# A change to a kernel

A Trainium2 kernel in Tile for eight cores. Each change is traced through the code before it is run; then its result is given, and at the end why.

## The inputs

From the reference program:

~~~python
kernel_name = 'mk_adaln_d1_jaxref_r4_e1c3d7'
~~~

The reference program's inputs, by name, type and shape, before any split over the cores:

~~~text
L0_attn_X: bfloat16 [4, 1024, 512]
L0_attn_Wq: bfloat16 [512, 512]
L0_attn_bq: bfloat16 [512]
L0_attn_Wk: bfloat16 [512, 512]
L0_attn_bk: bfloat16 [512]
L0_attn_Wv: bfloat16 [512, 512]
L0_attn_bv: bfloat16 [512]
L0_attn_Wo: bfloat16 [512, 512]
L0_attn_bo: bfloat16 [512]
L0_ffn_gate_w: bfloat16 [512, 64]
L0_ffn_bias: bfloat16 [64]
L0_ffn_w_gate: bfloat16 [64, 512, 192]
L0_ffn_w_up: bfloat16 [64, 512, 192]
L0_ffn_w_down: bfloat16 [64, 192, 512]
L0_ffn_ws_gate: bfloat16 [512, 192]
L0_ffn_ws_up: bfloat16 [512, 192]
L0_ffn_ws_down: bfloat16 [192, 512]
L0_c: bfloat16 [4, 512]
L0_wmod: bfloat16 [512, 3072]
~~~

## The kernel

This version passes the check below. Parts that the changes do not touch are left out, as marked.

~~~python
import numpy as np
import ml_dtypes
from concourse import mybir, bass
F32 = mybir.dt.float32
BF = mybir.dt.bfloat16
F16 = mybir.dt.float16
I32 = mybir.dt.int32
U32 = mybir.dt.uint32
ACT = mybir.ActivationFunctionType
OP = mybir.AluOpType
AX = mybir.AxisListType
GRP = [list(range(8))]
ALL8 = ("core_a", "core_b", "hbm")
def input_shard_spec():
    return {
        "L0_attn_X": (("core_a", "core_b"), None, None),
        "L0_attn_Wq": ("hbm", None),
        "L0_attn_Wk": ("hbm", None),
        "L0_attn_Wv": ("hbm", None),
        "L0_attn_bq": ("hbm",),
        "L0_attn_bk": ("hbm",),
        "L0_attn_bv": ("hbm",),
# ... lines 23 to 26 left out
    }
from concourse.libnrt import CoreAddress, get_dma_mask_from_physical, logical_to_physical_core_id
def exchange(tc, out, in_, rearrange=None, repeat=None):
    with tc.collective(replica_groups=GRP, shared_outs=[out], sems=1) as cc:
        (recv,) = cc.sems
        n = cc.remote_dma_broadcast_einops(out, in_, remote_sem=recv, rearrange=rearrange, repeat=repeat)
        cc.wait_inc(recv, n, acquire=[out])
def kernel(tc, ins, outs):
# ... lines 35 to 41 left out
    def const(pool, name, arr, dt, eng=None):
        npdt = {F32: np.float32, BF: bfnp, F16: np.float16}[dt]
        t = nc.inline_tensor(np.ascontiguousarray(arr.astype(npdt)), name="c_" + name)
        s = pool.tile(list(arr.shape), dt, name=name)
        (eng or nc.sync).dma_start(s[:], t[:])
        return s
    import contextlib
    import itertools
    with contextlib.ExitStack() as st:
        keep = st.enter_context(tc.sbuf_pool(name="keep", bufs=1))
        ps = st.enter_context(tc.psum_pool(name="ps", bufs=2))
        dram = st.enter_context(tc.tile_pool(name="dram", bufs=1, space=bass.MemoryType.DRAM))
        def psm():
            return ps.tile([128, 512], F32, name="sm", bufs=3)
        modb = keep.tile([128, 4, 2048], F32, name="modb")
        x_all = keep.tile([128, 8, 512], BF, name="x_all")
        WoT = keep.tile([128, 4, 512], BF, name="WoT")
        o_ab = keep.tile([128, 2, 8, 256], BF, name="o_ab")
# ... lines 60 to 67 left out
        mh = keep.tile([128, 8], F32, name="mh")
        nc.vector.memset(mh[:], -0.5)
        wz = p0.tile([128, 512], BF, name="wz")
        nc.vector.memset(wz[:], 0.0)
        dmy2 = p0.tile([128, 8], F32, name="dmy2")
        nc.scalar.activation(dmy2[:], mh[:], ACT.Exp)
        c_sb = p0.tile([4, 512], BF, name="c_sb")
        nc.sync.dma_start(c_sb[:], g["c"][:, :])
        qi = np.arange(128)
        NEG = -1e30
# ... lines 78 to 80 left out
        x_sb = p00.tile([128, 8, 512], BF, name="x_sb")
        xr = g["X"][0].rearrange("(t p) d -> p t d", p=128)
        nc.sync.dma_start(x_sb[:, 0:2], xr[:, 0:2])
        wm = p00.tile([128, 4, 384], BF, name="wm")
# ... lines 85 to 88 left out
        for nm in ("Wk", "Wq", "Wv"):
            w_sb[nm] = p00.tile([128, 2, 512], BF, name=nm + "s")
            nc.sync.dma_start(w_sb[nm][:], g[nm][:, :].rearrange("(o p) d -> p o d", p=128))
        bqk = p0.tile([128, 2, 2], BF, name="bqk")
# ... lines 93 to 95 left out
        if_ = keep.tile([128, 128], F32, name="if_")
        ih = keep.tile([128, 128], F16, name="ih")
        nc.gpsimd.tensor_copy(if_[:], ib)
        nc.gpsimd.tensor_copy(ih[:], ib)
        dmy = p0.tile([128, 8], F32, name="dmy")
        nc.gpsimd.memset(dmy[:], 1.0)
        nc.gpsimd.tensor_tensor(dmy[:], dmy[:], mh[:], OP.pow)
        warm = ps.tile([128, 512], F32, name="tr", bufs=1)
# ... lines 104 to 107 left out
        pt = ps.tile([128, 4, 4], BF, name="sm", bufs=3)
        for i in range(4):
            nc.tensor.transpose(pt[:, i, :], c_sb[:, i * 128:i * 128 + 128], ib[0:4, 0:4])
        cT = p0.tile([128, 16], F32, name="cT")
        nc.vector.tensor_copy(cT[:], pt[:].rearrange("p k b -> p (k b)"))
        e0 = p0.tile([128, 16], F32, name="e0")
        nc.scalar.activation(e0[:], cT[:], ACT.Exp, scale=-1.0)
# ... lines 115 to 117 left out
        sT = p0.tile([128, 2, 16], BF, name="sT")
# ... lines 119 to 125 left out
        mod_mine = p0.tile([128, 12], F32, name="mod_mine")
        nc.vector.tensor_copy(mod_mine[:], pm[:, 0:12])
        modT = p0.tile([128, 8, 12], F32, name="modT")
        exchange(tc, modT[:], mod_mine[:], repeat="R p f -> S p R f")
        mv = modT[:].rearrange("p r f -> p (r f)").rearrange("p (c b) -> p c b", b=4)
        sc1 = p0.tile([128, 8, 5], F32, name="sc1")
        nc.vector.memset(sc1[:], 0.0)
        nc.vector.tensor_copy(sc1[:, :, 0:4], mv[:, 0:8, :])
        scb = p0.tile([128, 8, 1], F32, name="scb")
        nc.vector.tensor_copy(scb[:], sc1[:, :, bass.ds(my_b, 1)])
        nc.vector.tensor_scalar(scb[:, 4:8, :], scb[:, 4:8, :], 1.0, None, op0=OP.add)
        sah = p0.tile([128, 4, 2], BF, name="sah")
        nc.vector.tensor_copy(sah[:, :, 0:1], scb[:, 0:4, :])
        nc.vector.tensor_tensor(sah[:, :, 1:2], scb[:, 0:4, :], sah[:, :, 0:1], OP.subtract)
        mf = keep.tile([128, 4, 4, 4], F32, name="mf")
        t0 = p0.tile([128, 4, 4], F32, name="t0")
# ... lines 142 to 149 left out
        pf = ps.tile([128, 512], F32, name="tr", bufs=1)
        nc.tensor.transpose(pf[0:64, 0:128], mf[:].rearrange("p s b k -> p (s b k)"), if_[:])
        mfT = p0.tile([64, 128], F32, name="mfT")
        nc.vector.tensor_copy(mfT[:], pf[0:64, 0:128])
        moddram = dram.tile([4, 4, 512], F32, name="moddram")
# ... lines 155 to 163 left out
        for nm in ("Wk", "Wq", "Wv"):
            wt = p0.tile([128, 4, 256], BF, name=nm + "T")
            pt = ps.tile([128, 4, 256], BF, name="sm", bufs=3)
            for k in range(4):
                for o in range(2):
                    nc.tensor.transpose(pt[:, k, o * 128:o * 128 + 128], w_sb[nm][:, o, k * 128:k * 128 + 128], ib)
            nc.scalar.copy(wt[:], pt[:])
            wT[nm] = wt
        st6 = p0.tile([128, 8, 6], F32, name="st6")
        mvr = p0.tile([128, 8, 2], F32, name="mvr")
        rstd = p0.tile([128, 8], F32, name="rstd")
        nmr = p0.tile([128, 8], F32, name="nmr")
        hhi = [p0.tile([128, 4, 512], F16, name=f"hhi{n}") for n in range(2)]
        hlo = [p0.tile([128, 4, 512], F16, name=f"hlo{n}") for n in range(2)]
        xn = [p00.tile([128, 512], F32, name="xn", bufs=8) for t in range(8)]
        for n in range(2):
            for t in range(4 * n, 4 * n + 4):
                nc.vector.bn_stats(st6[:, t, :], x_sb[:, t, :])
                nc.vector.bn_aggr(mvr[:, t, :], st6[:, t, :])
            ts = slice(4 * n, 4 * n + 4)
            nc.vector.tensor_scalar(rstd[:, ts], mvr[:, ts, 1], 1e-5, None, op0=OP.add)
            nc.gpsimd.tensor_tensor(rstd[:, ts], rstd[:, ts], mh[:, ts], OP.pow)
            nc.vector.scalar_tensor_tensor(nmr[:, ts], mvr[:, ts, 0], -1.0, rstd[:, ts], OP.mult, OP.mult)
            for t in range(4 * n, 4 * n + 4):
                if t % 2:
                    nc.vector.tensor_scalar(xn[t][:], x_sb[:, t, :], rstd[:, t:t + 1], nmr[:, t:t + 1], op0=OP.mult, op1=OP.add)
                else:
                    nc.scalar.activation(xn[t][:], x_sb[:, t, :], ACT.Identity, scale=rstd[:, t:t + 1], bias=nmr[:, t:t + 1])
            for k in range(4):
                if k % 2 == 0:
                    ptw = ps.tile([128, 2, 512], F32, name="big", bufs=2)
                pt = ptw[:, k % 2, :]
                for t in range(4):
                    nc.tensor.transpose(pt[:, t * 128:t * 128 + 128], xn[4 * n + t][:, k * 128:k * 128 + 128], if_[:])
                nc.scalar.activation(hhi[n][:, k, :], pt, ACT.Identity, scale=scb[:, 4 + k, :])
                nc.vector.scalar_tensor_tensor(hlo[n][:, k, :], pt, scb[:, 4 + k, :], hhi[n][:, k, :], OP.mult, OP.subtract)
        sc = float(32.0 ** -0.25)
        pb = psm()
        for qk, nm in ((0, "Wq"), (1, "Wk")):
            for o in range(2):
                for k in range(4):
                    nc.tensor.matmul(pb[:, (qk * 2 + o) * 2:(qk * 2 + o) * 2 + 2], wT[nm][:, k, o * 128:o * 128 + 128], sah[:, k, :], start=k == 0, stop=k == 3, skip_group_check=True)
        bqs = p0.tile([128, 2, 2], F32, name="bqs")
        nc.vector.tensor_reduce(bqs[:].rearrange("p a b -> p (a b)"), pb[:, 0:8].rearrange("p (a b) -> p a b", b=2), axis=AX.X, op=OP.add)
        nc.vector.tensor_tensor(bqs[:], bqs[:], bqk[:], OP.add)
        nc.vector.tensor_scalar(bqs[:], bqs[:], sc, None, op0=OP.mult)
        sar = p0.tile([128, 4, 2, 128], BF, name="sar")
        for k in range(4):
            nc.gpsimd.tensor_copy(sar[:, k], sah[:, k, :].unsqueeze(2).to_broadcast([128, 2, 128]))
        o_mine = [p1.tile([128, 8, 256], BF, name="o_mine")] * 2
        QS = [p1.tile([128, 4, 1024], F16, name=f"QS{o}") for o in range(2)]
        KS = [p1.tile([128, 4, 1024], F16, name=f"KS{o}") for o in range(2)]
        qn = [p0.tile([128, 1024], F16, name=f"qn{o}") for o in range(2)]
        kn = [p0.tile([128, 1024], F16, name=f"kn{o}") for o in range(2)]
        V = p1.tile([128, 8, 8, 65], F16, name="V")
        ql = [p0.tile([128, 1024], F16, name=f"ql{i}") for i in range(4)]
        one_d = nc.inline_tensor(np.concatenate([np.ones((1, 4096), np.float16), np.zeros((63, 4096), np.float16)]), name="c_one")
        def proj(o, qk, n):
            nm, nat = (("Wq", qn), ("Wk", kn))[qk]
            pq = psm()
            for i in range(8):
                src = hhi[n] if i < 4 else hlo[n]
                nc.tensor.matmul(pq[:], wT[nm][:, i % 4, o * 128:o * 128 + 128], src[:, i % 4, :], start=i == 0, stop=i == 7)
            sl_ = slice(n * 512, n * 512 + 512)
            nc.scalar.activation(nat[o][:, sl_], pq[:], ACT.Identity, scale=sc, bias=bqs[:, qk, o:o + 1])
            q32 = w2.tile([128, 512], F32, name="q32")
            nc.scalar.activation(q32[:], pq[:], ACT.Identity, scale=sc, bias=bqs[:, qk, o:o + 1])
            nc.gpsimd.tensor_tensor(ql[o * 2 + qk][:, sl_], q32[:], nat[o][:, sl_], OP.subtract)
        def stack(o, qk):
            S, nat = ((QS, qn), (KS, kn))[qk]
            lo = ql[o * 2 + qk]
            dh = dram.tile([128, 1024], F16, name=f"dh{o}{qk}")
            dl = dram.tile([128, 1024], F16, name=f"dl{o}{qk}")
            nc.sync.dma_start(dh[:], nat[o][:])
            nc.sync.dma_start(dl[:], lo[:])
            for j, src in enumerate((dh, dl, dh) if qk == 0 else (dh, dh, dl)):
                nc.sync.dma_start(S[o][j * 32:j * 32 + 32, :, :], src[:].rearrange("(h p) f -> p h f", h=4))
        proj(0, 1, 0)
        proj(0, 0, 0)
        nc.gpsimd.memset(V[:, :, :, 32:33], 1.0)
        s00.close()
        patx = contextlib.ExitStack()
        pa_ = patx.enter_context(tc.sbuf_pool(name="pat", bufs=2))
        CHB = [[(0, 512, 512)], [(1, 512, 512)], [(2, 512, 512)], [(3, 512, 512)], [(4, 512, 512)], [(5, 640, 384), (7, 896, 128)]]
        CHA = [[(0, 0, 512)], [(1, 128, 384), (3, 384, 128)], [(2, 256, 256), (6, 768, 256)]]
        ous = [pa_.tile([128, 8, 65], F32, name=f"ou{h}", bufs=1) for h in range(2)]
        for t in ous:
            nc.gpsimd.memset(t[:, 7, 33:65], 0.0)
        def row_max(p, order):
            o, pr = p // 2, p % 2
            for qh in order:
                full = o in stacked
                mx = pa_.tile([128, 2, 4, 2], F32, name=f"mxt{qh}")
                for i in range(4 * qh, 4 * qh + 4):
                    W = 128 * (i + 1)
                    for c0 in range(0, W, 512):
                        w = min(512, W - c0)
                        pp = ps.tile([128, 2, 512], F32, name="big", bufs=2)
                        for h in range(2):
                            r0 = 64 * pr + 32 * h
                            if full:
                                lhs, rhs = QS[o][:, 2 * pr + h, i * 128:i * 128 + 128], KS[o][:, 2 * pr + h, c0:c0 + w]
                            else:
                                lhs, rhs = qn[o][r0:r0 + 32, i * 128:i * 128 + 128], kn[o][r0:r0 + 32, c0:c0 + w]
                            nc.tensor.matmul(pp[:, h, 0:w], lhs, rhs, start=True, stop=True, skip_group_check=True)
                        if c0 + w == W:
                            for h in range(2):
                                nc.tensor.matmul(pp[:, h, w - 128:w], ib, mS, start=False, stop=True, skip_group_check=True)
                        nc.vector.tensor_reduce(mx[:, :, i % 4, c0 // 512], pp[:, :, 0:w], axis=AX.X, op=OP.max)
                        yield 0.07 + 2 * w / 960, mx[0:1, 0, i % 4, c0 // 512:c0 // 512 + 1]
                mneg = pa_.tile([128, 8], F32, name="mneg")
                if qh == 0:
                    nc.vector.tensor_scalar(mneg[:], mx[:].rearrange("p h i c -> p (h i) c")[:, :, 0], -1.0, None, op0=OP.mult)
                else:
                    nc.vector.tensor_reduce(mneg[:], mx[:].rearrange("p h i c -> p (h i) c"), axis=AX.X, op=OP.max, negate=True)
                pp = ps.tile([8, 128], F32, name="tr", bufs=1)
                nc.tensor.transpose(pp[0:8, 0:128], mneg[:], if_[:])
                mr = pa_.tile([8, 128], F16, name="mr")
                nc.scalar.copy(mr[:], pp[0:8, 0:128])
                maxed.add((p, qh))
                for h in range(2):
                    nc.scalar.dma_start(QS[o][96:97, 2 * pr + h, qh * 512:qh * 512 + 512], mr[4 * h:4 * h + 4, :])
        stacked = set()
        maxed = set()
        WAIT = object()
        PTs, loc = {}, {}
        def chunks(p, hh):
            o, pr = p // 2, p % 2
            hd = 2 * pr + hh
            PTs[p, hh] = PT = pa_.tile([128, 9, 512], F16, name="PT", bufs=3)
            for gi, grp in enumerate(CHB + CHA):
                while (p, 1 if gi < 6 else 0) not in maxed:
                    yield WAIT
                pp = psm()
                c0 = 0
                for j, q0, w in grp:
                    nc.tensor.matmul(pp[:, c0:c0 + w], KS[o][:, hd, j * 128:j * 128 + 128], QS[o][:, hd, q0:q0 + w],
                                     start=c0 == 0, stop=True, skip_group_check=True)
                    if q0 == j * 128:
                        nc.tensor.matmul(pp[:, c0:c0 + 128], ib, mT, start=False, stop=True, skip_group_check=True)
                    for q in range(q0, q0 + w, 128):
                        loc[(j, q // 128)] = (gi, c0 + q - q0)
                    c0 += w
                nc.scalar.activation(PT[:, gi, :], pp[:], ACT.Exp)
                yield 0.3
        def pv(p, hh):
            o, pr = p // 2, p % 2
            PT = PTs[p, hh]
            po = psm()
            for i in range(8):
                for j in range(i + 1):
                    gi, q0 = loc[(j, i)]
                    lhs, vv, c = PT[:, gi, q0:q0 + 128], V[:, j, p * 2 + hh, :], i * 65
                    if i < 7:
                        nc.tensor.matmul(po[:, c:c + 65], lhs, vv, start=j == 0, stop=j == i, skip_group_check=True)
                    else:
                        nc.tensor.matmul(po[:, c:c + 33], lhs, vv[:, 0:33], start=j == 0, stop=False, skip_group_check=True)
                        nc.tensor.matmul(po[:, c:c + 32], lhs, vv[:, 33:65], start=False, stop=j == i, skip_group_check=True)
                if i % 2:
                    yield (0.1, 0.2, 0.35, 0.55)[i // 2]
            eng = nc.vector if p == 3 or (p, hh) == (1, 1) else nc.gpsimd
            ou = ous[hh]
            nc.scalar.copy(ou[:].rearrange("p i d -> p (i d)")[:, 0:488], po[:, 0:488])
            rc = pa_.tile([128, 8, 1], F32, name="rc")
            nc.vector.reciprocal(rc[:], ou[:, :, 32:33])
            os_ = pa_.tile([128, 8, 32], F32, name="os_")
            nc.vector.tensor_tensor(os_[:], ou[:, :, 0:32], ou[:, :, 33:65], OP.add)
            c0 = pr * 64 + hh * 32
            nc.vector.tensor_tensor(o_mine[o][:, :, c0:c0 + 32], os_[:], rc[:].to_broadcast([128, 8, 32]), OP.mult)
            o32 = pa_.tile([128, 8, 32], F32, name="o32", bufs=1)
            eng.tensor_tensor(o32[:], os_[:], rc[:].to_broadcast([128, 8, 32]), OP.mult)
            eng.tensor_tensor(o_mine[o][:, :, 128 + c0:160 + c0], o32[:], o_mine[o][:, :, c0:c0 + 32], OP.subtract)
        def step(p, hh, prev):
            m, q = chunks(p, hh), pv(*prev) if prev else iter(())
            for i, v in enumerate(m):
                yield v
                if v is not WAIT and i >= 1:
                    w = next(q, None)
                    if w is not None:
                        yield w
            yield from q
        loads = []
        def gated(src):
            if loads:
                dst, el, dr = loads.pop(0)
                nc.gpsimd.tensor_copy(el, src)
                nc.gpsimd.dma_start(dst, dr)
        steps = [0]
        def weave(main, fill, alpha):
            budget = 0.0
            for d, src in main:
                steps[0] += 1
                if steps[0] > 26:
                    gated(src)
                budget += d * alpha
                while budget > 0.0:
                    c = next(fill, None)
                    if c is None:
                        return
                    if c is WAIT:
                        budget = min(budget, 0.0)
                        break
                    budget -= c
        def vproj():
            pbv = psm()
            for i in range(8):
                nc.tensor.matmul(pbv[:, 0:256], sar[:, i % 4, i // 4, :], wT["Wv"][:, i % 4, :], start=i == 0, stop=i == 7)
            bv2 = p0.tile([128, 256], F32, name="bv2")
            nc.vector.tensor_tensor(bv2[:], pbv[:, 0:256], bv_b[:], OP.add)
            yield 1.0
            for t in range(8):
                pv = psm()
                for i in range(8):
                    src = hhi[t // 4] if i < 4 else hlo[t // 4]
                    nc.tensor.matmul(pv[:, 0:256], src[:, i % 4, (t % 4) * 128:(t % 4) * 128 + 128], wT["Wv"][:, i % 4, :], start=i == 0, stop=i == 7)
                v32 = w2.tile([128, 256], F32, name="v32")
                vh = v32[:].rearrange("p (h d) -> p h d", h=8)
                nc.vector.tensor_tensor(v32[:], pv[:, 0:256], bv2[:], OP.add)
                nc.scalar.copy(V[:, t, :, 0:32], vh)
                nc.gpsimd.tensor_tensor(V[:, t, :, 33:65], vh, V[:, t, :, 0:32], OP.subtract)
                yield 0.53
        def fill0():
            proj(0, 1, 1)
            yield 0.1
            proj(0, 0, 1)
            yield 3.6
            stack(0, 1)
            stack(0, 0)
            stacked.add(0)
            yield from vproj()
            for n in range(2):
                for qk in (1, 0):
                    proj(1, qk, n)
                    yield 2.1
            stack(1, 1)
            stack(1, 0)
            stacked.add(1)
        def maxes():
            for p in range(4):
                yield from row_max(p, (0, 1) if p == 0 else (1, 0))
        for o in range(2):
            nc.sync.dma_start(KS[o][96:128, :, :], one_d[0:32, :])
            nc.sync.dma_start(QS[o][96:128, :, :], one_d[32:64, :])
        bv_b = p0.tile([128, 256], BF, name="bv_b")
        nc.sync.dma_start(bv_b[:], g["bv"][:].unsqueeze(0).to_broadcast([128, 256]))
        main = maxes()
        weave(main, fill0(), 0.8)
        s0.close()
        pw = st.enter_context(tc.sbuf_pool(name="pw", bufs=1, side="right"))
        wg = pw.tile([128, 8, 4, 192], BF, name="wg")
        wu = pw.tile([128, 8, 4, 192], BF, name="wu")
        wd = pw.tile([96, 8, 2, 512], BF, name="wd")
        sg = pw.tile([128, 4, 192], BF, name="sg")
        su = pw.tile([128, 4, 192], BF, name="su")
        sd = pw.tile([96, 2, 512], BF, name="sd")
# ... lines 419 to 433 left out
        dm_e = pad((ae_e[:, None] == np.tile(ar(8), 8)[None, :]) * 1.0)
        dm_a = pad((ae_a[:, None] == np.repeat(ar(12), 8)[None, :]) * 1.0)
        cf = const(pw, "cf", np.concatenate([np.tile(rst.reshape(1, 256), (128, 1)),
                                             np.tile(kbase.reshape(1, 64), (128, 1)), dm_e, dm_a], axis=1), F32)
# ... lines 438 to 444 left out
        gw = keep.tile([128, 4, 64], BF, name="gw")
        bo_b = keep.tile([128, 512], BF, name="bo_b")
        eb_b = keep.tile([128, 64], BF, name="eb_b")
# ... lines 448 to 451 left out
        gwf = keep.tile([128, 4, 64], F32, name="gwf")
        nc.gpsimd.tensor_copy(gwf[:], gw[:])
        ones32 = pat2.tile([128, 128], F32, name="ones32")
        nc.gpsimd.memset(ones32[:], 1.0)
        gp = pat2.tile([128, 4, 4, 64], F32, name="gp")
        gs = pat2.tile([128, 512], F32, name="gs")
        Gh = pw.tile([128, 4, 4, 64], F16, name="Gh")
        Gl = pw.tile([128, 4, 4, 64], F16, name="Gl")
        lgc = pw.tile([128, 2, 4, 64], F32, name="lgc")
        def prep_gp():
            for i, sec in ((1, 1), (0, 2)):
                for b in range(4):
                    nc.gpsimd.tensor_tensor(gp[:, :, b], gwf[:], mf[:, sec, b, :].unsqueeze(2).to_broadcast([128, 4, 64]), OP.mult)
                gk = gp[:].rearrange("p k b e -> p k (b e)")
                if i == 0:
                    nc.gpsimd.tensor_copy(Gh[:], gp[:])
                    nc.gpsimd.tensor_tensor(Gl[:], gp[:], Gh[:], OP.subtract)
                nc.gpsimd.tensor_tensor(gk[:, 0:2], gk[:, 0:2], gk[:, 2:4], OP.add)
                nc.gpsimd.tensor_tensor(gs[:, i * 256:i * 256 + 256], gk[:, 0], gk[:, 1], OP.add)
                yield 0.1
        def prep_router():
            pc = ps.tile([128, 512], F32, name="tr", bufs=1)
            nc.tensor.matmul(pc[:], ones32[:], gs[:], start=True, stop=True)
            nc.vector.tensor_copy(lgc[:].rearrange("p i b e -> p (i b e)"), pc[:])
            yield 1.0
        def zipped(main, side, skip, rate):
            acc = 0.0
            for i, v in enumerate(main):
                yield v
                acc += rate if i >= skip else 0.0
                if acc >= 1.0:
                    acc -= 1.0
                    w = next(side, None)
                    if w is not None:
                        yield w
            yield from side
        nc.sync.dma_start(bo_b[:], g["bo"][:].unsqueeze(0).to_broadcast([128, 512]))
        nc.sync.dma_start(eb_b[:], g["bias"][:].unsqueeze(0).to_broadcast([128, 64]))
        xg = pw.tile([128, 4, 512], F32, name="xg")
        pas = []
        oTs = {}
        def wo_t(b, tag):
            pt = ps.tile([128, 4, 128], BF, name=tag, bufs={"tr": 1, "sm": 3}[tag])
            for k in range(4):
                nc.tensor.transpose(pt[:, k, :], o_all[0][:, 2 * b + k % 2, (k // 2) * 128:(k // 2) * 128 + 128], ib)
            oTs[b] = pw.tile([128, 4, 128], BF, name="oTa", bufs=3)
            nc.scalar.copy(oTs[b][:], pt[:])
        def wo_m(b):
            if b % 2 == 0:
                pas.append(ps.tile([128, 2, 512], F32, name="big", bufs=2))
            for k in range(4):
                nc.tensor.matmul(pas[b // 2][:, b % 2, :], oTs[b][:, k, :], WoT[:, 2 * (k % 2), :], start=k == 0, stop=False, skip_group_check=True)
                if k % 2:
                    yield 0.5
        def half_wo():
            for b in range(3):
                wo_t(b, "sm")
            yield from wo_m(0)
            wo_t(3, "sm")
            for b in range(1, 4):
                yield from wo_m(b)
        def prep_wot():
            for kk in range(2):
                pt = ps.tile([128, 2, 512], BF, name="sm", bufs=3)
                for k in range(2):
                    for o in range(4):
                        nc.tensor.transpose(pt[:, k, o * 128:o * 128 + 128], wo_sb[:, o, (kk * 2 + k) * 128:(kk * 2 + k) * 128 + 128], ib)
                nc.vector.tensor_copy(WoT[:, kk * 2:kk * 2 + 2, :], pt[:])
                yield 0.6
        def prep_xg():
            for b in range(4):
                nc.vector.tensor_tensor(xg[:, b, :], bo_b[:], modb[:, b, 0:512], OP.mult)
                nc.vector.tensor_tensor(xg[:, b, :], xg[:, b, :], x_all[:, 2 * b, :], OP.add)
                yield 0.1
        def fill1():
            prev = None
            for p in range(2):
                for hh in range(2):
                    yield from step(p, hh, prev)
                    prev = (p, hh)
            yield from step(2, 0, prev)
            exchange(tc, o_all[0], o_mine[0][:], rearrange="R p S f -> S p R f")
            yield from zipped(step(2, 1, (2, 0)), itertools.chain(prep_wot(), prep_gp(), prep_xg()), 1, 0.6)
            order = tc.manual_schedule(engines={mybir.EngineType.PE, mybir.EngineType.DVE, mybir.EngineType.Activation})
            order.__enter__()
            yield from zipped(itertools.chain(step(3, 0, (2, 1)), step(3, 1, (3, 0)), pv(3, 1)), prep_router(), 16, 1.0)
            exchange(tc, o_all[1], o_mine[1][:], rearrange="R p S f -> S p R f")
            yield from half_wo()
            order.__exit__(None, None, None)
        fill = fill1()
        weave(main, fill, 0.8)
        while loads:
            dst, el, dr = loads.pop(0)
            nc.gpsimd.dma_start(dst, dr)
        for _ in fill:
            pass
        patx.close()
        s1.close()
        p2 = st.enter_context(tc.sbuf_pool(name="ph2", bufs=1, reuse_waits="tile"))
        v2 = st.enter_context(tc.sbuf_pool(name="v2", bufs=2, reuse_waits="tile"))
        Gts = [p2.tile([128, 6, 512], BF, name=f"Gt{i}") for i in range(3)]
        dmy3 = p2.tile([128, 8], F32, name="dmy3")
        nc.scalar.activation(dmy3[:], mh[:], ACT.Sigmoid)
        x1 = xg
        h2T = p2.tile([128, 4, 4, 128], F16, name="h2T")
        sum1 = p2.tile([128, 4], F32, name="sum1")
        ssq = p2.tile([128, 4], F32, name="ssq")
        nmn = p2.tile([128, 4], F32, name="nmn")
        rs2 = p2.tile([128, 4], F32, name="rs2")
        nm2 = p2.tile([128, 4], F32, name="nm2")
        h2d = dram.tile([4, 8, 128, 512], F16, name="h2d")
        cum = p2.tile([128, 256], F32, name="cum")
        lgp = ps.tile([128, 256], F32, name="tr", bufs=1)
        A = {}
        lgf = sb_ = p2.tile([128, 4, 64], F32, name="sb_")
        bas = tmp = p2.tile([128, 4, 64], F32, name="tmp")
        def s1(b):
            pt = ps.tile([128, 4, 128], BF, name="sm", bufs=3)
            for k in range(4):
                nc.tensor.transpose(pt[:, k, :], o_all[1][:, 2 * b + k % 2, (k // 2) * 128:(k // 2) * 128 + 128], ib)
            A["oT", b] = oT = v2.tile([128, 4, 128], BF, name="oT")
            (nc.vector.tensor_copy if b % 2 else nc.scalar.copy)(oT[:], pt[:])
        def sM(b):
            A["pa", b] = pa = pas[b // 2][:, b % 2, :]
            for k in range(4):
                nc.tensor.matmul(pa, A["oT", b][:, k, :], WoT[:, 2 * (k % 2) + 1, :], start=False, stop=k == 3, skip_group_check=True)
        def sA(b):
            A["xn", b] = t1 = v2.tile([128, 512], F32, name="x2n", bufs=4)
            nc.vector.tensor_tensor(t1[:], A["pa", b], modb[:, b, 0:512], OP.mult)
            c = slice(b, b + 1)
            nc.vector.scalar_tensor_tensor(x1[:, b, :], t1[:], 1.0, xg[:, b, :], OP.mult, OP.add, accum_out=sum1[:, c])
            nc.vector.tensor_scalar(nmn[:, c], sum1[:, c], -1.0 / 512.0, None, op0=OP.mult)
            nc.scalar.activation(t1[:], x1[:, b, :], ACT.Square, bias=nmn[:, c], accum_out=ssq[:, c])
        def sB(b):
            c = slice(b, b + 1)
            nc.vector.tensor_scalar(rs2[:, c], ssq[:, c], 1.0 / 512.0, 1e-5, op0=OP.mult, op1=OP.add)
            nc.gpsimd.tensor_tensor(rs2[:, c], rs2[:, c], mh[:, c], OP.pow)
            nc.gpsimd.tensor_tensor(nm2[:, c], nmn[:, c], rs2[:, c], OP.mult)
        def sT(b):
            A["pt", b] = pt = ps.tile([128, 512], F32, name="sm", bufs=3)
            for k in range(4):
                nc.tensor.transpose(pt[:, k * 128:k * 128 + 128], x1[:, b, k * 128:k * 128 + 128], if_[:])
            A["hi", b] = hi = v2.tile([128, 512], F16, name="xb", bufs=4)
            nc.scalar.copy(hi[:], pt[:])
        def sL(b):
            A["lo", b] = lo = v2.tile([128, 512], F16, name="xb", bufs=4)
            nc.vector.tensor_tensor(lo[:], A["pt", b][:], A["hi", b][:], OP.subtract)
        def sG(b, part):
            for k in range(4):
                w = A[part, b][:, k * 128:k * 128 + 128]
                for q, G in enumerate((Gh, Gl) if part == "hi" else (Gh,)):
                    nc.tensor.matmul(lgp[:, b * 64:b * 64 + 64], w, G[:, k, b, :], start=part == "hi" and k == 0 and q == 0, stop=part == "lo" and k == 3, skip_group_check=True)
        def sX(b):
            nc.scalar.activation(A["xn", b][:], x1[:, b, :], ACT.Identity, scale=rs2[:, b:b + 1], bias=nm2[:, b:b + 1])
        def sF(b):
            nc.vector.scalar_tensor_tensor(bas[:, b, :], lgc[:, 0, b, :], nm2[:, b:b + 1], lgc[:, 1, b, :], OP.mult, OP.add)
            nc.vector.scalar_tensor_tensor(lgf[:, b, :], lgp[:, b * 64:b * 64 + 64], rs2[:, b:b + 1], bas[:, b, :], OP.mult, OP.add)
        def sm(b):
            hm = A["xn", b]
            nc.gpsimd.tensor_tensor(hm[:], hm[:], modb[:, b, 1024:1536], OP.mult)
        def sh(b):
            A["h2", b] = h2 = v2.tile([128, 512], F16, name="h2", bufs=4)
            nc.gpsimd.tensor_tensor(h2[:], A["xn", b][:], modb[:, b, 512:1024], OP.add)
        def s5(b):
            share(b, h2d[b], A["h2", b][:], repeat="R p f -> S R p f")
        def share(i, dst, src, **kw):
            n = cc.remote_dma_broadcast_einops(dst, src, remote_sem=cc.sems[i], **kw)
            cc.wait_inc(cc.sems[i], n, acquire=[dst])
        sa_ = p2.tile([96, 2, 512], BF, name="sa_")
        pgs = {}
        def h2_t(b):
            pt = ps.tile([128, 4, 128], F16, name="sm", bufs=3)
            for k in range(4):
                nc.tensor.transpose(pt[:, k, :], A["h2", b][:, k * 128:k * 128 + 128], ih[:])
            nc.scalar.copy(h2T[:, :, b, :], pt[:])
        def shared(f, u, half):
            if f not in pgs:
                pgs[f] = ps.tile([128, 1024], F32, name="big", bufs=2)
            w, c = (sg, su)[u], u * 512 + half * 256
            for k in range(4):
                nc.tensor.matmul(pgs[f][0:96, c:c + 256], w[:, k, f * 96:f * 96 + 96], h2T[:, k, 2 * half:2 * half + 2].rearrange("p b t -> p (b t)"),
                                 start=k == 0, stop=k == 3, skip_group_check=True)
        sgm = p2.tile([128, 4, 64], F32, name="sgm")
        selR = p2.tile([128, 8, 8, 4], BF, name="selR")
        codeR = p2.tile([128, 8, 8, 4], F32, name="codeR")
        Yd = dram.tile([8, 8, 96, 512], BF, name="Yd")
        selv_r, code_r = selR[:].rearrange("p c e b -> p c (e b)"), codeR[:].rearrange("p c e b -> p c (e b)")
        second = contextlib.ExitStack()
        cc = second.enter_context(tc.collective(replica_groups=GRP, shared_outs=[h2d[b] for b in range(4)] + [selv_r, code_r] + [Yd[q] for q in range(8)], sems=14))
        order = tc.manual_schedule(engines={mybir.EngineType.PE, mybir.EngineType.DVE, mybir.EngineType.Activation, mybir.EngineType.Pool})
        order.__enter__()
        s1(0)
        s1(1)
        s1(2)
        sM(0)
        sM(1)
        s1(3)
        sM(2)
        sA(0)
        sT(0)
        sM(3)
        sA(1)
        sB(0)
        sT(1)
        sG(0, "hi")
        sL(0)
        sX(0)
        sA(2)
        sB(1)
        sG(0, "lo")
        sT(2)
        sG(1, "hi")
        sL(1)
        sm(0)
        sX(1)
        sA(3)
        sB(2)
        sG(1, "lo")
        sT(3)
        sG(2, "hi")
        sL(2)
        sh(0)
        s5(0)
        sF(0)
        sB(3)
        sG(2, "lo")
        sG(3, "hi")
        sL(3)
        sG(3, "lo")
        sm(1)
        sh(1)
        s5(1)
        sF(1)
        sF(2)
        sX(2)
        sF(3)
        nc.scalar.activation(sgm[:], lgf[:], ACT.Sigmoid)
        sX(3)
        sm(2)
        sh(2)
        nc.vector.tensor_tensor(sb_[:], sgm[:], eb_b[:].unsqueeze(1).to_broadcast([128, 4, 64]), OP.add)
        gsv = sb_[:].rearrange("p b (g e) -> p (b g) e", e=8)
        H = p2.tile([128, 32, 4], F32, name="hi4")
        L = p2.tile([128, 32, 4], F32, name="lo4")
        nc.vector.tensor_tensor(H[:], gsv[:, :, 0:4], gsv[:, :, 4:8], OP.max)
        nc.vector.tensor_tensor(L[:], gsv[:, :, 0:4], gsv[:, :, 4:8], OP.min)
        n = 4
        while n > 1:
            n //= 2
            H2 = p2.tile([128, 32, n], F32, name=f"H{n}")
            L2 = p2.tile([128, 32, n], F32, name=f"L{n}")
            M2 = p2.tile([128, 32, n], F32, name=f"M{n}")
            nc.vector.tensor_tensor(M2[:], H[:, :, 0:n], H[:, :, n:2 * n], OP.min)
            nc.vector.tensor_tensor(L2[:], L[:, :, 0:n], L[:, :, n:2 * n], OP.max)
            nc.vector.tensor_tensor(H2[:], H[:, :, 0:n], H[:, :, n:2 * n], OP.max)
            nc.vector.tensor_tensor(L2[:], L2[:], M2[:], OP.max)
            H, L = H2, L2
        gsc = p2.tile([128, 4, 8], F32, name="gsc")
        nc.vector.tensor_tensor(gsc[:], H[:].rearrange("p (b g) o -> p b (g o)", b=4), L[:].rearrange("p (b g) o -> p b (g o)", b=4), OP.add)
        g8 = p2.tile([128, 4, 8], F32, name="g8")
        pen = p2.tile([128, 4, 8], F32, name="pen")
        for b in range(4):
            nc.vector.max(g8[:, b, :], gsc[:, b, :])
        nc.vector.tensor_tensor(pen[:], gsc[:], g8[:, :, 3:4].to_broadcast([128, 4, 8]), OP.is_lt)
        nc.vector.scalar_tensor_tensor(tmp[:].rearrange("p b (g e) -> p (b g) e", e=8), pen[:].rearrange("p b g -> p (b g)").unsqueeze(2).to_broadcast([128, 32, 8]),
                                       -1e30, gsv, OP.mult, OP.add)
        t8 = p2.tile([128, 4, 8], F32, name="t8")
        for b in range(4):
            nc.vector.max(t8[:, b, :], tmp[:, b, :])
        selS = p2.tile([128, 8, 8, 4], BF, name="selS")
        selv = selS[:].rearrange("p g e b -> p b g e")
        for b in range(4):
            nc.vector.tensor_scalar(selv[:, b], tmp[:, b, :].rearrange("p (g e) -> p g e", e=8), t8[:, b, 5:6], None, op0=OP.is_ge)
        h2_t(0)
# ... lines 726 to 735 left out
        smm = p2.tile([128, 4], F32, name="smm")
# ... lines 737 to 745 left out
        pp = ps.tile([128, 2, 256], F32, name="tr", bufs=1)
# ... lines 747 to 754 left out
        pos = p2.tile([128, 256], F32, name="pos")
        nc.vector.tensor_tensor(pos[:].rearrange("p (t e) -> p t e", e=8), cum[:].rearrange("p (e t) -> p t e", e=8), pp[:, 0, 0:256].rearrange("p (t e) -> p t e", e=8), OP.add)
        val = p2.tile([128, 256], F32, name="val")
        nc.vector.scalar_tensor_tensor(v_s(val[:]), v_s(pos[:]), 96.0, ms_, OP.is_lt, OP.mult)
        pv1 = p2.tile([128, 256], F32, name="pv1")
        nc.vector.scalar_tensor_tensor(pv1[:], pos[:], 1.0, val[:], OP.add, OP.mult)
        code = p2.tile([128, 8, 8, 4], F32, name="code")
        nc.scalar.copy(code[:].rearrange("p c e b -> p b (c e)"), v_s(pv1[:]))
        share(5, code_r, code[:].rearrange("p c e b -> p c (e b)"), rearrange="R p S f -> S p R f")
        posi = p2.tile([128, 256], I32, name="posi")
        nc.vector.tensor_scalar(posi[:], pv1[:], -1.0, None, op0=OP.add)
        bmi = p2.tile([128, 256], I32, name="bmi")
        nc.vector.tensor_scalar(bmi[:], posi[:], 7, None, op0=OP.bitwise_and)
        bh = p2.tile([128, 256], F16, name="bh")
        nc.vector.tensor_copy(bh[:], bmi[:])
        ah = p2.tile([128, 256], F16, name="ah")
        nc.vector.tensor_tensor(ah[:], posi[:], bmi[:], OP.subtract)
        oA = p2.tile([128, 32, 12, 8], BF, name="oA")
        Ys = [oA[:].rearrange("p t a e -> p (t a e)")[0:96, i * 512:i * 512 + 512] for i in range(6)] + [p2.tile([96, 512], BF, name=f"Y{i}")[:] for i in (6, 7)]
        oB = p2.tile([128, 32, 8, 8], F16, name="oB")
# ... lines 775 to 779 left out
        for f in range(2):
            ss = v2.tile([128, 512], F32, name="x2n", bufs=4)[0:96, :]
# ... lines 782 to 787 left out
        pr = p2.tile([96, 8, 8], F32, name="pr")
        nc.vector.tensor_tensor(pr[:].rearrange("p j e -> p (j e)"), px[0:96, 0:64], dme, OP.mult)
        slot = p2.tile([96, 8], F32, name="slot")
        nc.vector.tensor_reduce(slot[:], pr[:], axis=AX.X, op=OP.add)
        D = p2.tile([96, 12, 8], F16, name="D")
# ... lines 793 to 795 left out
        idx = p2.tile([96, 8], U32, name="idx")
# ... lines 797 to 800 left out
        B = {}
        def g0(e):
            if e < 4:
                B["xb", e] = xb = v2.tile([128, 512], F16, name="xb", bufs=4)[0:96, :]
            else:
                B["xb", e] = xb = oB[:].rearrange("p t j e -> p (t j e)")[0:96, (e - 4) * 512:(e - 3) * 512]
            nc.gpsimd.indirect_dma_start(out=xb, out_offset=None, in_=h2rows, in_offset=bass.IndirectOffsetOnAxis(ap=idx[:, e:e + 1], axis=0), compute_op=OP.bypass)
        def g0t(e):
            xb = B["xb", e]
            pt = ps.tile([128, 4, 128], F16, name="tr", bufs=1)
            for k in range(4):
                nc.tensor.transpose(pt[:, k, 0:96], xb.rearrange("s (p k) -> s k p", k=4)[:, k, :], ih[0:96, 0:96])
            XT = v2.tile([128, 4, 96], F16, name="XT")
            nc.vector.tensor_copy(XT[:], pt[:, :, 0:96])
            B["XT", e] = XT
        def g1(e):
            XT = B["XT", e]
            B["pg", e] = pg = ps.tile([96, 4, 96], F32, name="big", bufs=2)
            for f in range(4):
                w = wg if f < 2 else wu
                for k in range(4):
                    nc.tensor.matmul(pg[:, f, :], w[:, e, k, (f % 2) * 96:(f % 2) * 96 + 96], XT[:, k, :], start=k == 0, stop=k == 3, skip_group_check=True)
        def g2(e):
            pg = B["pg", e]
            sl = v2.tile([96, 2, 96], F32, name="sl")
            nc.scalar.activation(sl[:], pg[:, 0:2, :], ACT.Sigmoid)
            nc.vector.tensor_tensor(sl[:], sl[:], pg[:, 0:2, :], OP.mult)
            ae = v2.tile([96, 2, 96], BF, name="ae")
# ... lines 829 to 832 left out
            Y = Ys[e]
            nc.scalar.copy(Y, py[0:96, :])
            B["n", e] = cc.remote_dma_broadcast_einops(Yd[e], Y, remote_sem=cc.sems[6 + e], repeat="R p f -> S R p f")
        order = tc.manual_schedule(engines={mybir.EngineType.Pool})
# ... lines 837 to 863 left out
        k8 = p2.tile([128, 4, 8], F32, name="k8")
        for b in range(4):
            nc.vector.max(k8[:, b, :], kk_[:, b, :])
        has = p2.tile([128, 32], BF, name="has")
# ... lines 868 to 870 left out
        fl = p2.tile([1, 32], I32, name="fl")
        nc.vector.tensor_copy(fl[:], pn[0:1, 0:32])
        kidx = p2.tile([128, 4, 8], U32, name="kidx")
        k8c = p2.tile([128, 4, 8], F32, name="k8c")
# ... lines 875 to 878 left out
        eq_ = v2.tile([128, 512], F32, name="x2n", bufs=4)
        eq = eq_[:, 0:384].rearrange("p (k m) -> p k m", k=6)
        wk = p2.tile([128, 4, 6], F32, name="wk")
# ... lines 882 to 893 left out
        C = {}
        def c1(b):
            C["dg", b] = dg = v2.tile([128, 6, 128], BF, name="dg", bufs=3)
            for k in range(6):
                nc.scalar.activation(dg[:, k, :], ib, ACT.Copy, scale=wk[:, b, k:k + 1])
            C["Gt", b] = Gts[(3 - b) % 3]
        def c1g(b, groups):
            Gt = C["Gt", b]
            def fetch(*ks):
                for k in ks:
                    nc.gpsimd.indirect_dma_start(out=Gt[:, k, :], out_offset=None, in_=Yrows, in_offset=bass.IndirectOffsetOnAxis(ap=kidx[:, b, k:k + 1], axis=0), compute_op=OP.bypass)
            for ks in groups:
                with tc.If(flags[b, ks[0]] > 0):
                    fetch(*ks)
        def c2(b):
# ... lines 909 to 914 left out
            t2 = v2.tile([128, 512], F32, name="x2n", bufs=4)
            nc.vector.tensor_tensor(t2[:], po[:], modb[:, b, 1536:2048], OP.mult)
            om = v2.tile([128, 512], BF, name="om", bufs=4)
            nc.vector.tensor_tensor(om[:], t2[:], x1[:, b, :], OP.add)
            C["om", b] = om
            for arm in tc.SwitchCoreId([mybir.EngineType.Pool]):
                r = arm.logical % 8
                to0 = lambda q: logical_to_physical_core_id(arm.logical - r, arm.node_id_4) if q < 0 else get_dma_mask_from_physical(
                    logical_to_physical_core_id(arm.logical - r + q, arm.node_id_4), to0(-1))
                dst = CoreAddress.from_physical(to0(-1))
                if r:
                    cc.remote_dma(oalls[b][:, r, :], om[:], remote_sem=cc.sems[b], pid=dst.pnc, routing_id=dst.rid, dma_engine_mask=to0(r))
                else:
                    if b == 3:
                        cc.wait_entry_barrier(synchronizes=oalls)
                    cc.wait_inc(cc.sems[b], sum(to0(q).bit_count() for q in range(1, 8)), acquire=[oalls[b]])
        def c3(b):
            ob = out[b].rearrange("(r p) f -> p r f", p=128)
            with tc.If(sp_pid == 0):
                nc.sync.dma_start(ob[:, 0], C["om", b][:])
                for r in (slice(1, 5), slice(5, 8)):
                    nc.sync.dma_start(ob[:, r], oalls[b][:, r])
# ... lines 937 to 957 left out
~~~

## The check

Each version is built for the chip and then run in the instruction-level simulator with its race detector on. The run must end, and the outputs must be finite and agree with the reference within bounds. A version can fail by a data race, a semaphore race, a deadlock, NaN or inf, wrong values, a read of memory that it has not written, or a refusal by the build. The simulator fills memory that was never written with NaN and refuses most reads of bytes that still belong to an earlier tile. Tile gives a tile its slot at its first write; tiles of one tag take their slots in the order in which the code first writes them, while other ready work may be reordered; a deadlock over slots is found when the kernel is built. The race detector takes semaphore waits and drains, with what follows from them, as order. Queue order serves between TensorE's matmuls and transposes, except in the row-tile case below; on another engine it does not order a compute instruction's write after an earlier compute instruction's read, whatever the distance. It also counts as data races, when nothing orders them, two engines on one PSUM bank and 32-partition quadrant, reads included; two matmuls from different row tiles of one tiling mode into one bank and quadrant; and two Pool instructions in which different Q7 cores both read or both write the same 16 partitions, the cores being counted from each operand's start partition. A wait on an engine's compute instruction covers its earlier compute instructions. Most reads of SBUF or PSUM bytes last written under another tensor's name are refused, padding included.

## Change 1, to the kernel above

~~~diff
--- before.py
+++ after.py
@@ -310,7 +310,7 @@
             o, pr = p // 2, p % 2
             PT = PTs[p, hh]
             po = psm()
-            for i in range(8):
+            for i in (4, 5, 6, 7, 0, 1, 2, 3):
                 for j in range(i + 1):
                     gi, q0 = loc[(j, i)]
                     lhs, vv, c = PT[:, gi, q0:q0 + 128], V[:, j, p * 2 + hh, :], i * 65
@@ -335,9 +335,12 @@
             eng.tensor_tensor(o_mine[o][:, :, 128 + c0:160 + c0], o32[:], o_mine[o][:, :, c0:c0 + 32], OP.subtract)
         def step(p, hh, prev):
             m, q = chunks(p, hh), pv(*prev) if prev else iter(())
+            last = (p, hh) == (3, 1)
+            if last:
+                q = itertools.chain(q, pv(p, hh))
             for i, v in enumerate(m):
                 yield v
-                if v is not WAIT and i >= 1:
+                if v is not WAIT and i >= 1 and not (last and i > 6):
                     w = next(q, None)
                     if w is not None:
                         yield w
@@ -534,7 +537,7 @@
             yield from zipped(step(2, 1, (2, 0)), itertools.chain(prep_wot(), prep_gp(), prep_xg()), 1, 0.6)
             order = tc.manual_schedule(engines={mybir.EngineType.PE, mybir.EngineType.DVE, mybir.EngineType.Activation})
             order.__enter__()
-            yield from zipped(itertools.chain(step(3, 0, (2, 1)), step(3, 1, (3, 0)), pv(3, 1)), prep_router(), 16, 1.0)
+            yield from zipped(itertools.chain(step(3, 0, (2, 1)), step(3, 1, (3, 0))), prep_router(), 16, 1.0)
             exchange(tc, o_all[1], o_mine[1][:], rearrange="R p S f -> S p R f")
             yield from half_wo()
             order.__exit__(None, None, None)
@@ -570,7 +573,7 @@
             for k in range(4):
                 nc.tensor.transpose(pt[:, k, :], o_all[1][:, 2 * b + k % 2, (k // 2) * 128:(k // 2) * 128 + 128], ib)
             A["oT", b] = oT = v2.tile([128, 4, 128], BF, name="oT")
-            (nc.vector.tensor_copy if b % 2 else nc.scalar.copy)(oT[:], pt[:])
+            (nc.vector.tensor_copy if b == 1 else nc.scalar.copy)(oT[:], pt[:])
         def sM(b):
             A["pa", b] = pa = pas[b // 2][:, b % 2, :]
             for k in range(4):
@@ -642,16 +645,16 @@
         order.__enter__()
         s1(0)
         s1(1)
+        sM(0)
         s1(2)
-        sM(0)
         sM(1)
         s1(3)
+        sA(0)
         sM(2)
-        sA(0)
         sT(0)
-        sM(3)
         sA(1)
         sB(0)
+        sM(3)
         sT(1)
         sG(0, "hi")
         sL(0)
~~~

### Trace

1. The hunks, in order.
   - `pv`: the block order becomes 4, 5, 6, 7, 0, 1, 2, 3. It touches `po` (tag `sm`, 3 slots) and reads `PT` and `V`.
   - `step`: for (3, 1), `q` becomes `pv(3, 0)` chained with `pv(3, 1)`, and pulls stop once `i > 6`.
   - `fill1`: the trailing `pv(3, 1)` leaves the chain.
   - `s1`: the copy for b = 3 moves from VectorE to ScalarE.
   - Second phase: `sM(0)` goes before `s1(2)`, `sA(0)` before `sM(2)`, and `sM(3)` after `sB(0)`.

2. Does the new block order break accumulation in `po`? Block i owns columns 65i to 65i+64, and block 7 owns 455 to 487, all within one bank. Each block finishes its j loop before the next `start=j == 0`. By the Trainium skill's PSUM page, a first matmul clears the bank's written-bits and leaves data alone, so finished blocks 4 to 7 survive the clears by 0 to 3. In block 7, the 33-column matmul at j = 0 sets its bits, so the 32-column one with `start=False` adds. The final copy of 488 columns finds every column written. This hunk alone is sound.

3. The yields remain four: `if i % 2` fires at i = 5, 7, 1, 3, with indices 2, 3, 0, 1 into the tuple. Nothing goes out of range.

4. Where does each `PT` block sit? `CHB` gives gi 0 to 5 and `CHA` gives gi 6 to 8. Rows j = 0 to 4 with queries 4 to 7 sit in gi 0 to 4. Group 5 holds j = 5 (queries 5 to 7) and j = 7 (query 7). Group 8 is `[(2, 256, 256), (6, 768, 256)]`, so `loc[(6, 6)] = (8, 256)` and `loc[(6, 7)] = (8, 384)`. Row j = 6 appears nowhere else. Blocks 6 and 7 therefore need gi 8, the last group written.

5. Can `WAIT` items shift the count in `step(3, 1)`? `step(3, 0)` is exhausted first, and its own groups already waited for (3, 1) and (3, 0) in `maxed`. None is yielded in `step(3, 1)`, so `i` equals gi.

6. Pulls in `step(3, 1)`, by hand:
   - i = 0: no pull; `PTs[3, 1]` is set and gi 0 is written.
   - i = 1: `pv(3, 0)` blocks 4, 5. i = 2: blocks 6, 7. i = 3: blocks 0, 1. i = 4: blocks 2, 3.
   - i = 5: `pv(3, 0)` runs its epilogue and ends; the chain enters `pv(3, 1)`, which runs blocks 4 and 5. They need gi 0 to 5, all emitted.
   - i = 6: `not (last and i > 6)` is still true, so blocks 6 and 7 of `pv(3, 1)` are emitted now.
   - i = 7 and 8: gi 7 and gi 8 are written, with no pull.

7. At i = 6, block 6 with j = 6 issues a matmul with `lhs = PT[:, 8, 256:384]`. The only writer of those bytes under this tile is `nc.scalar.activation(PT[:, gi, :], pp[:], ACT.Exp)` at gi = 8, which comes two groups later in the code. Block 7 with j = 6 reads `PT[:, 8, 384:512]` equally early.

8. Might dependency tracking put the write first? Dependencies come from the order in which accesses are traced: the read is traced first, so the later activation becomes a write after that read. TensorE is also under `manual_schedule`. The read stays early on every schedule.

9. What do the bytes hold? Tag `PT` has `bufs=3` and this is the eighth tile, so the slot served an earlier head whose group 8 was written. This tile took the slot at its gi 0 write, and gi 8 is still the earlier tile's data. That read is refused, so finite wrong values never become the first symptom.

10. Remaining places. The epilogue of `pv(3, 1)` runs in `yield from q`, before the second `exchange`, so `o_mine` is complete in code order. Live `sm` tiles are one `po` and rotating `pp`, because the copy out of `po(3, 0)` precedes the first write of `po(3, 1)`.

11. `oT` has two slots. `s1(2)` reuses the one that `sM(0)`, now earlier, has read, and `s1(3)` follows `sM(1)`. `sA(0)` needs only `sM(0)`, which precedes it. `sM(3)` still precedes `sA(3)`, its reader. A ScalarE copy from PSUM to bf16 SBUF is legal. TensorE waits in `sT(0)` for `sA(0)`, which waits on nothing later, so no cycle appears.

12. Weighing: the reordering in the second phase closes. The certain fault is the sixth pull, which sends blocks 6 and 7 ahead of gi 8. The forecast is a refused read of `PT[:, 8, 256:384]` holding another tile's data.

Verdict before the run: it reads memory that it has not written, or goes out of bounds (chance of passing: 3 in 100).

### Result

The version read memory that it had not written, or went out of bounds.

~~~text
concourse.bass_interp.WorkerFailure: Worker process crashed during simulation: 1 (exit code 1), 3 (exit code 1), 4 (exit code 1), 7 (exit code 1)
Worker 1 raised RuntimeError: Attempt to read data for sbuf tensor PT_1763 (id: 159) accessed memory that's potentially conflicting with
- PT_1412 (line 293, id: 145)
(The other workers' errors a
~~~

## Trying a fix

Steps 6, 7 and 9 found it: PT_1763 (id 159) is the tile read, PT_1412 (line 293, id 145) the earlier holder of its bytes; the message is cut after that. The pull at i = 6 must go, since blocks 6 and 7 need gi 8; blocks 4 and 5 stay early.

~~~diff
--- before.py
+++ after.py
@@ -341,5 +341,5 @@
             for i, v in enumerate(m):
                 yield v
-                if v is not WAIT and i >= 1 and not (last and i > 6):
+                if v is not WAIT and i >= 1 and not (last and i > 5):
                     w = next(q, None)
                     if w is not None:
~~~

Blocks 4 and 5 of pv(3, 1) still follow gi 5 and read only gi 0 to 5. Blocks 6, 7 and 0 to 3 now run in `yield from q`, after gi 8. The new po stays live across the tiles of gi 6, 7 and 8, leaving two slots that free themselves, as in earlier heads. The second-phase reordering was hidden by the first fault but shows no cycle, so the remaining risk is small. Chance of passing: 88 in 100.

The patched version passed the check.

The run confirms that dropping the pull at i = 6 removes the refused read and that the other hunks pass beside it; no hunk was tested alone, and the patched version was not run on a chip. The patch cures the fault, since every block of `pv(3, 1)` is now traced after its groups. It gives up blocks 6 and 7 between gi 6 and gi 7; the early blocks 4 and 5 stay.

## Why change 1 failed

The deciding rule is the check's own: most reads of bytes still owned by an earlier tile are refused, and this matmul's read is one of them. `loc` is not keyed by head, so `loc[(6, 6)]` already answered (8, 256) before this head's group 8 was written, and the lookup gave no sign of the missing write. The kernel before the change ran `pv(3, 1)` only after the whole of `step(3, 1)`.

A chip (not run) would be harmed: by the code, the matmul would take another head's exponentials.

The trace in hindsight. Steps 6 and 7 decided it, and both hold. Step 9 foresaw the refusal. Recounted: the eighth tile of three slots likely shares its slot with the fifth, head (2, 0).

The patched version keeps the new block order, the chained `pv`, the ScalarE copy for b = 3 and the moved `sM` and `sA` calls. Its pass agrees with steps 2, 3, 10 and 11 in the simulator; it settles nothing about the chip. No second fault showed, and no deciding step rested on left-out lines.

To carry over. When a consumer generator is pulled into its producer's loop, tabulate for each trip which groups are already emitted and which groups the pulled blocks read. A lookup table left over from an earlier head will not reveal a missing write.
